# Deferring the transposed-probability and group evacuations on ScalarE and VectorE by one quarter in the software-pipelined batch body

A Trainium2 kernel in raw Bass, reviewed for correctness before it was run.

## The reference

~~~python
import numpy as np
import jax
import jax.numpy as jnp
def _softmax(x, axis=-1):
    return jax.nn.softmax(x, axis=axis)
def _gelu(x):
    return jax.nn.gelu(x, approximate=True)
def _silu(x):
    return jax.nn.silu(x)
def _sigmoid(x):
    return jax.nn.sigmoid(x)
def _layernorm(x, axis=-1, eps=1e-5):
    m = jnp.mean(x, axis=axis, keepdims=True)
    v = jnp.var(x, axis=axis, keepdims=True)
    return (x - m) / jnp.sqrt(v + eps)
def _scatter_add(tgt, idx, src, axis=0):
    return tgt.at[idx].add(src)
def _segment_sum(src, seg, n):
    return jax.ops.segment_sum(src, seg, n)
kernel_name = 'mk_adj_preln_d2_adj_512_a17071'
def setup_inputs(seed: int = 0):
    np.random.seed(seed)
    _w = jnp.asarray
    def _rec_inputs():
        import jax
        import jax.numpy as jnp
        _gk = jax.random.key(seed)
        x = -0.0002928 + 1 * jax.random.normal(jax.random.fold_in(_gk, 1), (32, 512, 512), jnp.float32)
        _a = jax.random.bernoulli(jax.random.fold_in(_gk, 2), 0.015625, (512, 512))
        _a = jnp.logical_or(_a, jnp.eye(512, dtype=bool))
        _af = _a.astype(jnp.float32)
        adj = _af
        return x, adj
    x, adj = _rec_inputs()
    def _L0_gnn_setup():
        import jax, jax.numpy as jnp
        import numpy as np
        B, N, D = (4, 2048, 512)
        H, HD = (8, 64)
        key = jax.random.key(seed)
        ks = jax.random.split(key, 6)
        x = jax.random.normal(ks[0], (B, N, D), dtype=jnp.float32)
        adj = (jax.random.uniform(ks[1], (N, N)) < 0.1).astype(jnp.float32)
        adj = jnp.maximum(adj, jnp.eye(N, dtype=jnp.float32))
        s = 0.02
        Wq = jax.random.normal(ks[2], (D, H * HD), dtype=jnp.float32) * s
        Wk = jax.random.normal(ks[3], (D, H * HD), dtype=jnp.float32) * s
        Wv = jax.random.normal(ks[4], (D, H * HD), dtype=jnp.float32) * s
        bq = jnp.zeros((H * HD,), dtype=jnp.float32)
        bk = jnp.zeros((H * HD,), dtype=jnp.float32)
        bv = jnp.zeros((H * HD,), dtype=jnp.float32)
        return {'x': x, 'adj': adj, 'Wq': Wq, 'bq': bq, 'Wk': Wk, 'bk': bk, 'Wv': Wv, 'bv': bv}
    _L0_gnn_all = _L0_gnn_setup()
    _L0_gnn_in = {k: v for k, v in _L0_gnn_all.items() if k in ('Wq', 'bq', 'Wk', 'bk', 'Wv', 'bv', )}
    del _L0_gnn_all
    def _L1_gnn_setup():
        import jax, jax.numpy as jnp
        import numpy as np
        B, N, F_IN, F_OUT = (16, 2048, 512, 512)
        key = jax.random.key(seed)
        k1, k2, k3 = jax.random.split(key, 3)
        x = jax.random.normal(k1, (B, N, F_IN), dtype=jnp.float32)
        adj = jax.random.uniform(k2, (N, N), dtype=jnp.float32)
        bound = np.sqrt(6.0 / F_OUT)
        weight = jax.random.uniform(k3, (F_IN, F_OUT), dtype=jnp.float32, minval=-bound, maxval=bound)
        bias = jnp.zeros((F_OUT,), dtype=jnp.float32)
        return {'x': x, 'adj': adj, 'weight': weight, 'bias': bias}
    _L1_gnn_all = _L1_gnn_setup()
    _L1_gnn_in = {k: v for k, v in _L1_gnn_all.items() if k in ('weight', 'bias', )}
    del _L1_gnn_all
    return {
        "x": x,
        "adj": adj,
        "L0_gnn_Wq": _L0_gnn_in["Wq"],
        "L0_gnn_bq": _L0_gnn_in["bq"],
        "L0_gnn_Wk": _L0_gnn_in["Wk"],
        "L0_gnn_bk": _L0_gnn_in["bk"],
        "L0_gnn_Wv": _L0_gnn_in["Wv"],
        "L0_gnn_bv": _L0_gnn_in["bv"],
        "L1_gnn_weight": _L1_gnn_in["weight"],
        "L1_gnn_bias": _L1_gnn_in["bias"],
    }
def reference(x, adj, L0_gnn_Wq, L0_gnn_bq, L0_gnn_Wk, L0_gnn_bk, L0_gnn_Wv, L0_gnn_bv, L1_gnn_weight, L1_gnn_bias):
    import jax
    import jax.numpy as jnp
    def _L0_gnn_ref(x, adj, Wq, bq, Wk, bk, Wv, bv):
        import jax, jax.numpy as jnp
        import numpy as np
        B, N, D = (4, 2048, 512)
        H, HD = (8, 64)
        b, n, _ = x.shape
        q = (x @ Wq + bq).reshape(b, n, H, HD)
        k = (x @ Wk + bk).reshape(b, n, H, HD)
        v = (x @ Wv + bv).reshape(b, n, H, HD)
        scores = jnp.einsum('bihd,bjhd->bhij', q, k) / jnp.sqrt(jnp.float32(HD))
        mask = jnp.where(adj == 0, jnp.float32(-1000000000.0), jnp.float32(0.0))
        scores = scores + mask[None, None, :, :]
        weights = jax.nn.softmax(scores, axis=-1)
        out = jnp.einsum('bhij,bjhd->bihd', weights, v)
        return out.reshape(b, n, H * HD)
    def _L1_gnn_ref(x, adj, weight, bias):
        import jax, jax.numpy as jnp
        import numpy as np
        B, N, F_IN, F_OUT = (16, 2048, 512, 512)
        deg = adj.sum(axis=1)
        deg_inv_sqrt = jnp.where(deg > 0, jax.lax.rsqrt(deg), 0.0)
        norm_adj = adj * deg_inv_sqrt[:, None] * deg_inv_sqrt[None, :]
        support = jnp.einsum('bni,io->bno', x, weight)
        output = jnp.einsum('nm,bmo->bno', norm_adj, support)
        return output + bias
    h = jnp.maximum(_layernorm(x, axis=-1), 0.0)
    x = x + _L0_gnn_ref(h, adj, L0_gnn_Wq, L0_gnn_bq, L0_gnn_Wk, L0_gnn_bk, L0_gnn_Wv, L0_gnn_bv)
    h = jnp.maximum(_layernorm(x, axis=-1), 0.0)
    x = x + _L1_gnn_ref(h, adj, L1_gnn_weight, L1_gnn_bias)
    return x
_drawn_inputs = setup_inputs
def setup_inputs(seed=0):
    import zlib
    import numpy as np
    out = dict(_drawn_inputs(seed))
    spreads = {'L0_gnn_bq': (0.0, 0.8),
     'L0_gnn_bk': (0.0, 0.8),
     'L0_gnn_bv': (0.0, 0.1),
     'L1_gnn_bias': (0.0, 0.1)}
    factors = {'L0_gnn_Wq': 8.0, 'L0_gnn_Wk': 8.0}
    for name, (base, spread) in spreads.items():
        noise = np.random.default_rng([zlib.crc32(name.encode()), seed]).standard_normal(out[name].shape)
        drawn = base * np.exp(spread * noise) if base else spread * noise
        out[name] = jnp.asarray(drawn.astype(out[name].dtype))
    for name, factor in factors.items():
        out[name] = (out[name] * factor).astype(out[name].dtype)
    return out
~~~

## The kernel before

This version passed the check below.

~~~python
from contextlib import ExitStack
import concourse.bass as bass
from concourse import mybir
BATCH, TOK, DIM = 32, 512, 512
HEADS, HD = 8, 64
P = 128
TB = TOK // P
CB = DIM // P
PAIRS = HEADS // 2
GB = HEADS * TB
EPS = 1e-5
HI, LO = 0, 1
TERMS = ((HI, HI), (HI, LO), (LO, HI))
SCALE = HD ** -0.5
MASKED = 1e9
F32 = mybir.dt.float32
F32R = mybir.dt.float32r
ALU = mybir.AluOpType
ACT = mybir.ActivationFunctionType
AX_X = mybir.AxisListType.X
PLAN = (
    (("K", 1, 0), ("Q", 1, 0)),
    (("K", 2, 0), ("Q", 2, 0)),
    (("V", 2, 0), ("V", 3, 0)),
    (("K", 3, 0), ("Q", 3, 0), ("G", 0, -1)),
    (("X", 0, 1), ("G", 1, -1), ("X", 1, 1), ("X", 2, 1), ("G", 2, -1), ("X", 3, 1)),
    (("G", 3, -1), ("K", 0, 1), ("Q", 0, 1)),
    (("L", 0, -1), ("L", 1, -1), ("L", 2, -1)),
    (("L", 3, -1), ("V", 0, 1), ("V", 1, 1)),
)
BEFORE = tuple(("X", c, 0) for c in range(CB)) + tuple(("A", m, 0) for m in range(TB)) + (
    ("K", 0, 0), ("Q", 0, 0), ("V", 0, 0), ("V", 1, 0))
AFTER = tuple(("G", i, -1) for i in range(CB)) + tuple(("L", n, -1) for n in range(TB))
def parts(group):
    return (None,) if group[0] in "XA" else tuple(range(4))
def quarters(first, last):
    run = [("V", 0, 0), ("V", 1, 0)]
    out = []
    for step in PLAN:
        mine = []
        for g in step:
            if (first and g[2] < 0) or (last and g[2] > 0):
                continue
            mine += [(g, len(run) % 2, run[-2], c, c == parts(g)[-1]) for c in parts(g)]
            run.append(g)
        out.append([mine[q * len(mine) // TB:(q + 1) * len(mine) // TB] for q in range(TB)])
    return out
def straight(names, before):
    run = list(before)
    out = []
    for g in names:
        out += [(g, len(run) % 2, run[-2], c, c == parts(g)[-1]) for c in parts(g)]
        run.append(g)
    return out
def gnn_layers(nc, x, adj, wq, bq, wk, bk, wv, bv, w1, b1, out):
    with ExitStack() as ctx:
        def sb(name, shape, dt=F32):
            return ctx.enter_context(nc.sbuf_tensor(name, shape, dt))
        def bank(name):
            return ctx.enter_context(nc.psum_tensor(name, [P, 512], F32))
        def sem(name):
            return ctx.enter_context(nc.semaphore(name))
        WK = sb("WK", [P, 2, CB, DIM], F32R)
        WQ = sb("WQ", [P, 2, CB, DIM], F32R)
        WV = sb("WV", [P, 2, CB, DIM], F32R)
        W1 = sb("W1", [P, 2, CB, DIM], F32R)
        AT = sb("AT", [P, 2, TB, TOK], F32R)
        mask = sb("mask", [P, TB, TOK])
        bv_rows = sb("bv_rows", [P, DIM])
        b1_rows = sb("b1_rows", [P, DIM])
        bk_cols = sb("bk_cols", [P, PAIRS])
        bq_cols = sb("bq_cols", [P, PAIRS])
        ident = sb("ident", [P, P])
        hn = sb("hn", [P, TB, DIM])
        hT = sb("hT", [P, 2, CB, TOK], F32R)
        QS = sb("QS", [P, 2, 2, TOK], F32R)
        KS = sb("KS", [P, 2, 2, 2, TOK], F32R)
        VS = sb("VS", [P, TB, HEADS, 2, HD], F32R)
        probs = sb("probs", [P, 2, TB, TOK])
        PT = sb("PT", [P, TB, 2, TOK], F32R)
        osum = sb("osum", [P, TB, P])
        acc = sb("acc", [P, TB, DIM])
        res = sb("res", [P, TB, DIM])
        H1 = sb("H1", [P, 2, CB, TB, P], F32R)
        nmin = sb("nmin", [P, HEADS, TB])
        sums = sb("sums", [P, HEADS, TB])
        half = sb("half", [P, TB])
        deg = sb("deg", [P, TB])
        dpos = sb("dpos", [P, TB])
        dis = sb("dis", [P, TB])
        ln = [dict(stats=sb(f"stats{n}", [P, TB, 6]), mv=sb(f"mv{n}", [P, TB, 2]),
                   var=sb(f"var{n}", [P, TB]), rstd=sb(f"rstd{n}", [P, TB])) for n in range(2)]
        score_bank = [bank(f"score_bank{i}") for i in range(2)]
        turn_bank = [bank(f"turn_bank{i}") for i in range(2)]
        group_bank = [bank(f"group_bank{i}") for i in range(2)]
        o_bank = [bank(f"o_bank{i}") for i in range(2)]
        x_loaded, acc_loaded = sem("x_loaded"), sem("acc_loaded")
        adj_loaded, cols_loaded, rows_loaded = sem("adj_loaded"), sem("cols_loaded"), sem("rows_loaded")
        wk_loaded, wq_loaded, wv_loaded, w1_loaded = (sem(f"w{n}_loaded") for n in "kqv1")
        k_doubled = sem("k_doubled")
        res_free = sem("res_free")
        consts_ready, ident_ready, w_hi, w_split = sem("consts_ready"), sem("ident_ready"), sem("w_hi"), sem("w_split")
        w_scaled, bq_scaled = sem("w_scaled"), sem("bq_scaled")
        deg_step, deg_pow, dis_ready, adj_scaled, mask_ready = (
            sem(n) for n in ("deg_step", "deg_pow", "dis_ready", "adj_scaled", "mask_ready"))
        psum_ready = {k: sem(f"{k}_psum") for k in "XAKQVGL"}
        hi_ready = {k: sem(f"{k}_hi") for k in "XAKQVG"}
        done = {k: sem(f"{k}_done") for k in "XAKQVGL"}
        dve_gate = sem("dve_gate")
        stats_done = [sem(f"stats_done{n}") for n in range(2)]
        moments_done = [sem(f"moments_done{n}") for n in range(2)]
        var_done = [sem(f"var_done{n}") for n in range(2)]
        rstd_done = [sem(f"rstd_done{n}") for n in range(2)]
        normed = [sem(f"normed{n}") for n in range(2)]
        h1_hi, h1_done = sem("h1_hi"), sem("h1_done")
        scores_ready, masked, exp_done = sem("scores_ready"), sem("masked"), sem("exp_done")
        turned, pt_hi, pt_done, pv_done = sem("turned"), sem("pt_hi"), sem("pt_done"), sem("pv_done")
        o_lower, o_done = sem("o_lower"), sem("o_done")
        o_turned, rsums_done, att_done, att_added = sem("o_turned"), sem("rsums_done"), sem("att_done"), sem("att_added")
        acc_biased, res_ready = sem("acc_biased"), sem("res_ready")
        def need(eng, s, count):
            if not isinstance(count, int) or count > 0:
                eng.wait_ge(s, count)
        def nth(group, b):
            kind, i, db = group
            return 4 * (b + db) + i + 1
        x_rows = x.rearrange("b (t p) d -> b p t d", p=P)
        out_rows = out.rearrange("b (t p) d -> b p t d", p=P)
        block = ctx.enter_context(nc.Block())
        @block.sync
        def _(sp):
            sp.dma_start(hn[:], x_rows[0]).then_inc(x_loaded, 16)
            sp.dma_start(probs[:, 0], wk.rearrange("(c p) n -> p c n", p=P)).then_inc(wk_loaded, 16)
            sp.dma_start(probs[:, 1], wq.rearrange("(c p) n -> p c n", p=P)).then_inc(wq_loaded, 16)
            sp.dma_start(bk_cols[:], bk.rearrange("(c p) -> p c", p=P), allow_slow_non_contiguous=True).then_inc(cols_loaded, 16)
            sp.dma_start(bq_cols[:], bq.rearrange("(c p) -> p c", p=P), allow_slow_non_contiguous=True).then_inc(cols_loaded, 16)
            sp.dma_start(mask[:], adj.rearrange("(t p) n -> p t n", p=P)).then_inc(adj_loaded, 16)
            sp.dma_start(acc[:], wv.rearrange("(c p) n -> p c n", p=P)).then_inc(wv_loaded, 16)
            sp.dma_start(res[:], w1.rearrange("(c p) n -> p c n", p=P)).then_inc(w1_loaded, 16)
            sp.dma_start(bv_rows[:], bv.partition_broadcast(P)).then_inc(rows_loaded, 16)
            sp.dma_start(b1_rows[:], b1.partition_broadcast(P)).then_inc(res_free, 16)
            def double_k(b, p):
                sp.wait_ge(done["K"], 4 * b + p + 1)
                sp.dma_start(KS[HD:P, p % 2, 0].bitcast(F32), KS[0:HD, p % 2, 0].bitcast(F32)).then_inc(k_doubled, 16)
                sp.dma_start(KS[0:HD, p % 2, 1].bitcast(F32), KS[HD:P, p % 2, 1].bitcast(F32)).then_inc(k_doubled, 16)
            def load_acc(b):
                need(sp, h1_done, TB * b)
                sp.dma_start(acc[:], x_rows[b]).then_inc(acc_loaded, 16)
            def store(b):
                for n in range(TB):
                    sp.wait_ge(done["L"], 4 * b + n + 1)
                    sp.dma_start(out_rows[b, :, n], res[:, n]).then_inc(res_free, 16)
            def batch(b, first=False, last=False):
                if not last:
                    sp.wait_ge(psum_ready["X"], CB * (b + 1))
                    sp.dma_start(hn[:], x_rows[b + 1]).then_inc(x_loaded, 16)
                double_k(b, 1)
                double_k(b, 2)
                if not first:
                    load_acc(b)
                double_k(b, 3)
                if not last:
                    double_k(b + 1, 0)
                if not first:
                    store(b - 1)
            sp.wait_ge(w_split, 3)
            load_acc(0)
            double_k(0, 0)
            batch(0, first=True)
            with sp.Fori(1, BATCH - 1) as b:
                batch(b)
            batch(BATCH - 1, last=True)
            store(BATCH - 1)
            sp.wait_ge(res_free, 16 + 16 * TB * BATCH)
        @block.tensor
        def _(pe):
            def product(psum, wide, moving, c, stop, cols=slice(0, 512)):
                for n, (l, r) in enumerate(TERMS):
                    mm = nc.tensor.matmul(psum[:, cols], wide(l), moving(r),
                                          start=(c == 0 and n == 0), stop=(stop and n == 2))
                return mm
            def piece(group, bank, before, c, ends, b):
                kind, i, db = group
                psum = group_bank[bank]
                if not c:
                    if before is not None:
                        pe.wait_ge(done[before[0]], nth(before, b))
                    if kind in "KQV":
                        pe.wait_ge(done["X"], CB * (b + db + 1))
                    elif kind == "X":
                        pe.wait_ge(normed[0], TB * (b + db + 1))
                    elif kind == "A":
                        pe.wait_ge(adj_scaled, 1)
                    elif kind == "G":
                        pe.wait_ge(h1_done, TB * (b + db + 1))
                    elif kind == "L":
                        pe.wait_ge(done["G"], CB * (b + db + 1))
                if kind in "KQ":
                    w = WK if kind == "K" else WQ
                    mm = product(psum, lambda s: w[:, s, c, P * i:P * i + P], lambda s: hT[:, s, c], c, ends)
                elif kind == "V":
                    j = 2 * (i % 2) + c // 2
                    cols = slice(256 * (c // 2), 256 * (c // 2) + 256)
                    for k in (2 * (c % 2), 2 * (c % 2) + 1):
                        mm = product(psum, lambda s: hT[:, s, k, P * j:P * j + P],
                                     lambda s: WV[:, s, k, 256 * (i // 2):256 * (i // 2) + 256], k, k == CB - 1, cols)
                elif kind == "G":
                    mm = product(psum, lambda s: H1[:, s, i, c], lambda s: AT[:, s, c], c, ends)
                elif kind == "L":
                    mm = product(psum, lambda s: H1[:, s, c, i], lambda s: W1[:, s, c], c, ends)
                else:
                    src = hn if kind == "X" else res
                    for t in range(TB):
                        mm = nc.tensor.transpose(psum[:, P * t:P * t + P], src[:, t, P * i:P * i + P], ident[:])
                if ends:
                    mm.then_inc(psum_ready[kind], 1)
            def scores(b, h, i):
                g, pair = GB * b + TB * h + i, h // 2
                if i == 0 and h % 2 == 0:
                    pe.wait_ge(done["Q"], PAIRS * b + pair + 1)
                    pe.wait_ge(k_doubled, 32 * (PAIRS * b + pair + 1))
                need(pe, exp_done, g - 1)
                for s in (HI, LO):
                    mm = nc.tensor.matmul(score_bank[i % 2][:], QS[:, pair % 2, h % 2, P * i:P * i + P],
                                          KS[:, pair % 2, h % 2, s], start=(s == HI), stop=(s == LO))
                mm.then_inc(scores_ready, 1)
            def turn(b, h, j):
                k = GB * b + TB * h + j
                if j == 0:
                    pe.wait_ge(exp_done, GB * b + TB * (h + 1))
                need(pe, pt_done, k - 1)
                for i in range(TB):
                    mm = nc.tensor.transpose(turn_bank[j % 2][:, P * i:P * i + P],
                                             probs[:, h % 2, i, P * j:P * j + P], ident[:])
                mm.then_inc(turned, 1)
            def weigh(b, h, j):
                k = GB * b + TB * h + j
                if j == 0:
                    if h % 2 == 0:
                        need(pe, o_done, HEADS * b + h - 1)
                    else:
                        need(pe, att_done, PAIRS * b + h // 2)
                    if h % 4 == 0:
                        pe.wait_ge(done["V"], 4 * b + 2 * (h // 4) + 2)
                pe.wait_ge(pt_done, k + 1)
                for s in (HI, LO):
                    mm = nc.tensor.matmul(o_bank[h % 2][:], VS[:, j, h].rearrange("p s d -> p (s d)"), PT[:, j, s],
                                          start=(j == 0 and s == HI), stop=(j == TB - 1 and s == LO))
                mm.then_inc(pv_done, 1)
            def turn_out(b, p):
                pe.wait_ge(o_done, HEADS * b + 2 * p + 2)
                for i in range(TB):
                    mm = nc.tensor.transpose(o_bank[1][:, P * i:P * i + P], osum[:, i], ident[:])
                mm.then_inc(o_turned, 1)
            def batch(b, first=False, last=False):
                todo = quarters(first, last)
                for h in range(HEADS):
                    for q in range(TB):
                        if h + 1 < HEADS:
                            scores(b, h + 1, q)
                        elif not last:
                            scores(b + 1, 0, q)
                        for part in todo[h][q]:
                            piece(*part, b)
                        turn(b, h, q)
                        if q > 1:
                            weigh(b, h, q - 2)
                        elif h > 0:
                            weigh(b, h - 1, q + 2)
                        elif not first:
                            weigh(b - 1, HEADS - 1, q + 2)
                        if q == 3 and h % 2 == 0:
                            if h > 0:
                                turn_out(b, h // 2 - 1)
                            elif not first:
                                turn_out(b - 1, PAIRS - 1)
            pe.wait_ge(ident_ready, 1)
            for part in straight(BEFORE, (None, None)):
                if part[0] in (("K", 0, 0), ("Q", 0, 0), ("V", 0, 0)):
                    pe.wait_ge(w_split, {"K": 1, "Q": 2, "V": 3}[part[0][0]])
                piece(*part, 0)
            for q in range(TB):
                scores(0, 0, q)
            pe.wait_ge(w_split, 4)
            pe.wait_ge(done["A"], TB)
            batch(0, first=True)
            with pe.Fori(1, BATCH - 1) as b:
                batch(b)
            batch(BATCH - 1, last=True)
            weigh(BATCH - 1, HEADS - 1, TB - 2)
            weigh(BATCH - 1, HEADS - 1, TB - 1)
            turn_out(BATCH - 1, PAIRS - 1)
            for part in straight(AFTER, (("L", 2, -2), ("L", 3, -2))):
                piece(*part, BATCH)
        @block.scalar
        def _(act):
            def split_hi(w, raw, s, count):
                act.wait_ge(s, count)
                nc.scalar.copy(w[:, HI], raw).then_inc(w_hi, 1)
            def group_hi(group, bank, before, c, ends, b):
                kind, i, db = group
                psum = group_bank[bank]
                if kind == "L" or not ends:
                    return
                act.wait_ge(psum_ready[kind], nth(group, b))
                if kind in "KQ":
                    need(act, scores_ready, 2 * TB * (PAIRS * (b + db) + i - 1))
                    for e in range(2):
                        rows = slice(HD * e, HD * e + HD)
                        to = KS[rows, i % 2, e, HI] if kind == "K" else QS[rows, i % 2, e]
                        cols = bk_cols if kind == "K" else bq_cols
                        last = nc.scalar.activation(to, psum[rows, :], ACT.Identity, bias=cols[rows, i:i + 1])
                elif kind == "V":
                    need(act, pv_done, GB * (b + db - 1) + GB // 2 * (i // 2 + 1))
                    j, h = 2 * (i % 2), HEADS // 2 * (i // 2)
                    last = nc.scalar.copy(VS[:, j:j + 2, h:h + 4, HI],
                                          psum[:].rearrange("p (j h d) -> p j h d", j=2, d=HD))
                elif kind == "X":
                    last = nc.scalar.activation(hT[:, HI, i], psum[:], ACT.Relu)
                elif kind == "G":
                    last = nc.scalar.copy(H1[:, HI, i].rearrange("p t n -> p (t n)"), psum[:])
                elif kind == "A":
                    last = nc.scalar.mul(AT[:, HI, i], psum[:], dis[:, i:i + 1])
                last.then_inc(hi_ready[kind], 1)
            def exponent(b, h, i):
                g = GB * b + TB * h + i
                act.wait_ge(masked, g + 1)
                if i == 0:
                    need(act, turned, TB * (HEADS * b + h - 1))
                nc.scalar.activation(probs[:, h % 2, i], score_bank[i % 2][:], ACT.Exp, scale=-1.0,
                                     bias=nmin[:, h, i:i + 1], accum_out=sums[:, h, i:i + 1]).then_inc(exp_done, 1)
            def pt_hi_part(b, h, j):
                k = GB * b + TB * h + j
                act.wait_ge(turned, k + 1)
                need(act, pv_done, k - 3)
                nc.scalar.copy(PT[:, j, HI], turn_bank[j % 2][:]).then_inc(pt_hi, 1)
            def o_lower_half(b, h):
                act.wait_ge(pv_done, GB * b + TB * (h + 1))
                need(act, att_added, PAIRS * b + h // 2)
                rows = slice(HD * (h % 2), HD * (h % 2) + HD)
                nc.scalar.copy(osum[rows].rearrange("p i n -> p (i n)"), o_bank[h % 2][HD:P, :]).then_inc(o_lower, 1)
            def h1_hi_part(b, t):
                act.wait_ge(normed[1], TB * b + t + 1)
                nc.scalar.activation(H1[:, HI, :, t], acc[:, t].rearrange("p (c n) -> p c n", n=P),
                                     ACT.Relu).then_inc(h1_hi, 1)
            def batch(b, first=False, last=False):
                todo = quarters(first, last)
                for h in range(HEADS):
                    for q in range(TB):
                        if q == 2:
                            if h > 0:
                                o_lower_half(b, h - 1)
                            elif not first:
                                o_lower_half(b - 1, HEADS - 1)
                        if h + 1 < HEADS:
                            exponent(b, h + 1, q)
                        elif not last:
                            exponent(b + 1, 0, q)
                        for part in todo[h][q]:
                            group_hi(*part, b)
                        pt_hi_part(b, h, q)
                        if not first and (h, q) == (2, 2):
                            h1_hi_part(b - 1, 0)
                            h1_hi_part(b - 1, 1)
                        if not first and (h, q) == (2, 3):
                            h1_hi_part(b - 1, 2)
                            h1_hi_part(b - 1, 3)
            split_hi(WK, probs[:, 0], wk_loaded, 16)
            split_hi(WQ, probs[:, 1], w_scaled, 1)
            split_hi(WV, acc[:], wv_loaded, 16)
            split_hi(W1, res[:], w1_loaded, 16)
            act.wait_ge(bq_scaled, 1)
            act.wait_ge(cols_loaded, 32)
            act.wait_ge(dis_ready, 1)
            for part in straight(BEFORE, (None, None)):
                group_hi(*part, 0)
            act.wait_ge(w_split, 2)
            for q in range(TB):
                exponent(0, 0, q)
            batch(0, first=True)
            with act.Fori(1, BATCH - 1) as b:
                batch(b)
            batch(BATCH - 1, last=True)
            o_lower_half(BATCH - 1, HEADS - 1)
            for t in range(TB):
                h1_hi_part(BATCH - 1, t)
            for part in straight(AFTER, (("L", 2, -2), ("L", 3, -2))):
                group_hi(*part, BATCH)
        @block.vector
        def _(dve):
            def split_lo(w, raw, count):
                dve.wait_ge(w_hi, count)
                nc.vector.tensor_tensor(w[:, LO], raw, w[:, HI].bitcast(F32), ALU.subtract).then_inc(w_split, 1)
            def group_lo(group, bank, before, c, ends, b):
                kind, i, db = group
                psum = group_bank[bank]
                if not ends:
                    return
                if kind == "L":
                    dve.wait_ge(psum_ready["L"], nth(group, b))
                    last = nc.vector.tensor_tensor(res[:, i], psum[:], res[:, i], ALU.add)
                else:
                    dve.wait_ge(hi_ready[kind], nth(group, b))
                if kind in "KQ":
                    for e in range(2):
                        rows, other = slice(HD * e, HD * e + HD), slice(HD * (1 - e), HD * (1 - e) + HD)
                        hi = KS[rows, i % 2, e, HI] if kind == "K" else QS[rows, i % 2, e]
                        lo = KS[rows, i % 2, e, LO] if kind == "K" else QS[other, i % 2, e]
                        cols = bk_cols if kind == "K" else bq_cols
                        last = nc.vector.scalar_tensor_tensor(lo, psum[rows, :], cols[rows, i:i + 1],
                                                              hi.bitcast(F32), ALU.add, ALU.subtract)
                elif kind == "V":
                    j, h = 2 * (i % 2), HEADS // 2 * (i // 2)
                    last = nc.vector.tensor_tensor(VS[:, j:j + 2, h:h + 4, LO],
                                                   psum[:].rearrange("p (j h d) -> p j h d", j=2, d=HD),
                                                   VS[:, j:j + 2, h:h + 4, HI].bitcast(F32), ALU.subtract)
                elif kind == "X":
                    last = nc.vector.scalar_tensor_tensor(hT[:, LO, i], psum[:], 0.0, hT[:, HI, i].bitcast(F32),
                                                          ALU.max, ALU.subtract)
                elif kind == "G":
                    last = nc.vector.tensor_tensor(H1[:, LO, i].rearrange("p t n -> p (t n)"), psum[:],
                                                   H1[:, HI, i].rearrange("p t n -> p (t n)").bitcast(F32),
                                                   ALU.subtract)
                elif kind == "A":
                    last = nc.vector.scalar_tensor_tensor(AT[:, LO, i], psum[:], dis[:, i:i + 1],
                                                          AT[:, HI, i].bitcast(F32), ALU.mult, ALU.subtract)
                last.then_inc(done[kind], 1)
            def mask_scores(b, h, i):
                dve.wait_ge(scores_ready, GB * b + TB * h + i + 1)
                nc.vector.sem_inc(dve_gate, 1)
                nc.vector.tensor_tensor_reduce(score_bank[i % 2][:], score_bank[i % 2][:], mask[:, i], 1.0, 3.4e38,
                                               ALU.add, ALU.min, nmin[:, h, i:i + 1]).then_inc(masked, 1)
            def pt_lo_part(b, h, j):
                dve.wait_ge(pt_hi, GB * b + TB * h + j + 1)
                nc.vector.tensor_tensor(PT[:, j, LO], turn_bank[j % 2][:], PT[:, j, HI].bitcast(F32),
                                        ALU.subtract).then_inc(pt_done, 1)
            def o_add(b, h):
                dve.wait_ge(o_lower, HEADS * b + h + 1)
                rows = slice(HD * (h % 2), HD * (h % 2) + HD)
                both = osum[rows].rearrange("p i n -> p (i n)")
                nc.vector.tensor_tensor(both, o_bank[h % 2][0:HD, :], both, ALU.add).then_inc(o_done, 1)
            def invert_sums(b, p):
                dve.wait_ge(exp_done, 2 * TB * (PAIRS * b + p + 1))
                nc.vector.reciprocal(sums[:, 2 * p:2 * p + 2], sums[:, 2 * p:2 * p + 2]).then_inc(rsums_done, 1)
            def normalise_out(b, p):
                dve.wait_ge(rsums_done, PAIRS * b + p + 1)
                dve.wait_ge(o_turned, PAIRS * b + p + 1)
                nc.vector.tensor_tensor(
                    osum[:].rearrange("p i (h d) -> p i h d", d=HD),
                    o_bank[1][:].rearrange("p (i h d) -> p i h d", i=TB, d=HD),
                    sums[:, 2 * p:2 * p + 2].rearrange("p h i -> p i h").unsqueeze(3).to_broadcast([P, TB, 2, HD]),
                    ALU.mult).then_inc(att_done, 1)
            def ln_stats(n, b, src, t):
                nc.vector.bn_stats(ln[n]["stats"][:, t], src[:, t]).then_inc(stats_done[n], 1)
            def ln_moments(n, b):
                for t in range(TB):
                    if t == 0:
                        dve.wait_ge(stats_done[n], TB * (b + 1))
                        nc.vector.sem_inc(dve_gate, 1)
                    nc.vector.bn_aggr(ln[n]["mv"][:, t], ln[n]["stats"][:, t]).then_inc(moments_done[n], 1)
                dve.wait_ge(moments_done[n], TB * (b + 1))
                nc.vector.tensor_scalar(ln[n]["var"][:], ln[n]["mv"][:, :, 1], EPS, None, ALU.add).then_inc(var_done[n], 1)
            def ln_apply(n, b, src):
                dve.wait_ge(rstd_done[n], b + 1)
                for t in range(TB):
                    nc.vector.tensor_scalar(src[:, t], src[:, t], ln[n]["mv"][:, t, 0:1], ln[n]["rstd"][:, t:t + 1],
                                            ALU.subtract, ALU.mult).then_inc(normed[n], 1)
            def h1_lo_part(b, t):
                dve.wait_ge(h1_hi, TB * b + t + 1)
                nc.vector.scalar_tensor_tensor(H1[:, LO, :, t], acc[:, t].rearrange("p (c n) -> p c n", n=P), 0.0,
                                               H1[:, HI, :, t].bitcast(F32), ALU.max, ALU.subtract).then_inc(h1_done, 1)
            def batch(b, first=False, last=False):
                todo = quarters(first, last)
                for h in range(HEADS):
                    for q in range(TB):
                        if h + 1 < HEADS:
                            mask_scores(b, h + 1, q)
                        elif not last:
                            mask_scores(b + 1, 0, q)
                        if q == 2:
                            if h > 0:
                                o_add(b, h - 1)
                            elif not first:
                                o_add(b - 1, HEADS - 1)
                        if h % 2 == 1 and (h > 1 or not first):
                            bb, p = (b, h // 2 - 1) if h > 1 else (b - 1, PAIRS - 1)
                            if q == 0:
                                invert_sums(bb, p)
                                normalise_out(bb, p)
                        for part in todo[h][q]:
                            group_lo(*part, b)
                        pt_lo_part(b, h, q)
                        if not first:
                            ln_x1(b - 1, h, q)
                        if not last:
                            ln_x(b + 1, h, q)
            def ln_x1(b, h, q):
                if (h, q) == (1, 2):
                    dve.wait_ge(att_added, PAIRS * (b + 1))
                    ln_stats(1, b, acc, 0)
                    ln_stats(1, b, acc, 1)
                if (h, q) == (1, 3):
                    ln_stats(1, b, acc, 2)
                    ln_stats(1, b, acc, 3)
                if (h, q) == (2, 0):
                    ln_moments(1, b)
                if (h, q) == (2, 1):
                    dve.wait_ge(res_ready, b + 1)
                    ln_apply(1, b, acc)
                if (h, q) == (2, 2):
                    h1_lo_part(b, 0)
                    h1_lo_part(b, 1)
                if (h, q) == (2, 3):
                    h1_lo_part(b, 2)
                    h1_lo_part(b, 3)
            def ln_x(b, h, q):
                if (h, q) == (0, 0):
                    dve.wait_ge(x_loaded, 16 * (b + 1))
                if h == 0:
                    ln_stats(0, b, hn, q)
                if (h, q) == (1, 0):
                    ln_moments(0, b)
                if (h, q) == (3, 1):
                    ln_apply(0, b, hn)
            nc.vector.memset(half[:], -0.5).then_inc(consts_ready, 1)
            dve.wait_ge(x_loaded, 16)
            for t in range(TB):
                ln_stats(0, 0, hn, t)
            ln_moments(0, 0)
            dve.wait_ge(wq_loaded, 16)
            nc.vector.tensor_scalar(probs[:, 1], probs[:, 1], -SCALE, None, ALU.mult).then_inc(w_scaled, 1)
            dve.wait_ge(cols_loaded, 32)
            nc.vector.tensor_scalar(bq_cols[:], bq_cols[:], -SCALE, None, ALU.mult).then_inc(bq_scaled, 1)
            dve.wait_ge(adj_loaded, 16)
            nc.vector.tensor_reduce(deg[:], mask[:], AX_X, ALU.add).then_inc(deg_step, 1)
            dve.wait_ge(deg_step, 1)
            nc.vector.tensor_scalar(dpos[:], deg[:], 0.0, None, ALU.is_gt).then_inc(deg_step, 1)
            dve.wait_ge(deg_step, 2)
            nc.vector.tensor_scalar(deg[:], deg[:], 1.1754944e-38, None, ALU.max).then_inc(deg_step, 1)
            ln_apply(0, 0, hn)
            split_lo(WK, probs[:, 0], 1)
            split_lo(WQ, probs[:, 1], 2)
            split_lo(WV, acc[:], 3)
            split_lo(W1, res[:], 4)
            dve.wait_ge(deg_pow, 1)
            nc.vector.tensor_tensor(dis[:], dis[:], dpos[:], ALU.mult).then_inc(dis_ready, 1)
            dve.wait_ge(dis_ready, 1)
            dve.wait_ge(w_split, 4)
            for t in range(TB):
                last = nc.vector.tensor_scalar(res[:, t], mask[:, t], dis[:, t:t + 1], None, ALU.mult)
            last.then_inc(adj_scaled, 1)
            dve.wait_ge(adj_scaled, 1)
            nc.vector.tensor_scalar(mask[:], mask[:], 0.0, MASKED, ALU.is_equal, ALU.mult).then_inc(mask_ready, 1)
            for part in straight(BEFORE, (None, None)):
                group_lo(*part, 0)
            dve.wait_ge(mask_ready, 1)
            for q in range(TB):
                mask_scores(0, 0, q)
            batch(0, first=True)
            with dve.Fori(1, BATCH - 1) as b:
                batch(b)
            batch(BATCH - 1, last=True)
            o_add(BATCH - 1, HEADS - 1)
            invert_sums(BATCH - 1, PAIRS - 1)
            normalise_out(BATCH - 1, PAIRS - 1)
            dve.wait_ge(att_added, PAIRS * BATCH)
            for t in range(TB):
                ln_stats(1, BATCH - 1, acc, t)
            ln_moments(1, BATCH - 1)
            dve.wait_ge(res_ready, BATCH)
            ln_apply(1, BATCH - 1, acc)
            for t in range(TB):
                h1_lo_part(BATCH - 1, t)
            for part in straight(AFTER, (("L", 2, -2), ("L", 3, -2))):
                group_lo(*part, BATCH)
        @block.gpsimd
        def _(pool):
            def rstd(n, b):
                pool.wait_ge(var_done[n], b + 1)
                nc.gpsimd.tensor_tensor(ln[n]["rstd"][:], ln[n]["var"][:], half[:], ALU.pow).then_inc(rstd_done[n], 1)
            def add_bv(b):
                pool.wait_ge(acc_loaded, 16 * (b + 1))
                nc.gpsimd.tensor_tensor(acc[:], acc[:], bv_rows[:].unsqueeze(1).to_broadcast([P, TB, DIM]),
                                        ALU.add).then_inc(acc_biased, 1)
            def add_attention(b, p):
                pool.wait_ge(att_done, PAIRS * b + p + 1)
                if p == 0:
                    pool.wait_ge(acc_biased, b + 1)
                cols = slice(P * p, P * p + P)
                nc.gpsimd.tensor_tensor(acc[:, :, cols], acc[:, :, cols], osum[:], ALU.add).then_inc(att_added, 1)
            def add_bias(b):
                pool.wait_ge(att_added, PAIRS * (b + 1))
                pool.wait_ge(res_free, 16 + 16 * TB * b)
                nc.gpsimd.tensor_tensor(res[:], acc[:], b1_rows[:].unsqueeze(1).to_broadcast([P, TB, DIM]),
                                        ALU.add).then_inc(res_ready, 1)
            def batch(b, first=False, last=False):
                if not first:
                    add_attention(b - 1, PAIRS - 1)
                    add_bias(b - 1)
                    rstd(1, b - 1)
                    add_bv(b)
                add_attention(b, 0)
                if not last:
                    rstd(0, b + 1)
                add_attention(b, 1)
                add_attention(b, 2)
            nc.gpsimd.memset(ident[:], 0.0).then_inc(consts_ready, 1)
            pool.wait_ge(consts_ready, 2)
            nc.gpsimd.affine_select(out=ident[:], in_=ident[:], compare_op=ALU.not_equal, fill=1.0, base=0,
                                    pattern=[[-1, P]], channel_multiplier=1).then_inc(ident_ready, 1)
            rstd(0, 0)
            pool.wait_ge(deg_step, 3)
            nc.gpsimd.tensor_tensor(dis[:], deg[:], half[:], ALU.pow).then_inc(deg_pow, 1)
            pool.wait_ge(rows_loaded, 16)
            add_bv(0)
            batch(0, first=True)
            with pool.Fori(1, BATCH - 1) as b:
                batch(b)
            batch(BATCH - 1, last=True)
            add_attention(BATCH - 1, PAIRS - 1)
            add_bias(BATCH - 1)
            rstd(1, BATCH - 1)
_INS = ['x', 'adj', 'L0_gnn_Wq', 'L0_gnn_bq', 'L0_gnn_Wk', 'L0_gnn_bk', 'L0_gnn_Wv', 'L0_gnn_bv',
        'L1_gnn_weight', 'L1_gnn_bias']
def kernel(**inputs):
    import numpy as _np
    import concourse.bacc as _bacc
    from concourse import mybir as _mybir
    from concourse.bass_utils import run_bass_kernel_spmd as _run
    nc = _bacc.Bacc("TRN2", target_bir_lowering=False, num_devices=1, dynamic_dma_scratch_size=512)
    arrays, args = {}, []
    for name in _INS:
        a = _np.ascontiguousarray(inputs[name])
        arrays[f"in_{name}_dram"] = a
        args.append(nc.dram_tensor(f"in_{name}_dram", a.shape, _mybir.dt.from_np(a.dtype), kind="ExternalInput").ap())
    out = nc.dram_tensor("out_dram", (BATCH, TOK, DIM), _mybir.dt.float32, kind="ExternalOutput").ap()
    gnn_layers(nc, *args, out)
    r = _run(nc, [arrays], core_ids=[0])
    return r.results[0]["out_dram"]
~~~

## The change

The change takes the evacuation of each quarter's transposed probabilities and group-matmul results out of that quarter and runs it in the following one. VectorE can then serve the next quarter's `mask_scores` without first evacuating the current quarter's pieces and transposes. A helper, `previous`, names the parts left over from the preceding quarter, including those carried across a head or a batch. Short epilogues after the last batch drain what remains.

~~~diff
--- before.py
+++ after.py
@@ -44,8 +44,12 @@
             mine += [(g, len(run) % 2, run[-2], c, c == parts(g)[-1]) for c in parts(g)]
             run.append(g)
         out.append([mine[q * len(mine) // TB:(q + 1) * len(mine) // TB] for q in range(TB)])
     return out
+def previous(todo, h, q, first):
+    if (h, q) == (0, 0):
+        return [] if first else [(("V", 1, 0), 1, None, 3, True)]
+    return todo[h][q - 1] if q else todo[h - 1][TB - 1]
 def straight(names, before):
     run = list(before)
     out = []
     for g in names:
@@ -351,15 +355,20 @@
                             if h > 0:
                                 o_lower_half(b, h - 1)
                             elif not first:
                                 o_lower_half(b - 1, HEADS - 1)
+                        if q > 0:
+                            pt_hi_part(b, h, q - 1)
+                        elif h > 0:
+                            pt_hi_part(b, h - 1, TB - 1)
+                        elif not first:
+                            pt_hi_part(b - 1, HEADS - 1, TB - 1)
+                        for part in previous(todo, h, q, first):
+                            group_hi(*part, b)
                         if h + 1 < HEADS:
                             exponent(b, h + 1, q)
                         elif not last:
                             exponent(b + 1, 0, q)
-                        for part in todo[h][q]:
-                            group_hi(*part, b)
-                        pt_hi_part(b, h, q)
                         if not first and (h, q) == (2, 2):
                             h1_hi_part(b - 1, 0)
                             h1_hi_part(b - 1, 1)
                         if not first and (h, q) == (2, 3):
@@ -380,8 +389,9 @@
             batch(0, first=True)
             with act.Fori(1, BATCH - 1) as b:
                 batch(b)
             batch(BATCH - 1, last=True)
+            pt_hi_part(BATCH - 1, HEADS - 1, TB - 1)
             o_lower_half(BATCH - 1, HEADS - 1)
             for t in range(TB):
                 h1_hi_part(BATCH - 1, t)
             for part in straight(AFTER, (("L", 2, -2), ("L", 3, -2))):
@@ -476,8 +486,14 @@
                         if h + 1 < HEADS:
                             mask_scores(b, h + 1, q)
                         elif not last:
                             mask_scores(b + 1, 0, q)
+                        if q > 0:
+                            pt_lo_part(b, h, q - 1)
+                        elif h > 0:
+                            pt_lo_part(b, h - 1, TB - 1)
+                        elif not first:
+                            pt_lo_part(b - 1, HEADS - 1, TB - 1)
                         if q == 2:
                             if h > 0:
                                 o_add(b, h - 1)
                             elif not first:
@@ -486,11 +502,10 @@
                             bb, p = (b, h // 2 - 1) if h > 1 else (b - 1, PAIRS - 1)
                             if q == 0:
                                 invert_sums(bb, p)
                                 normalise_out(bb, p)
-                        for part in todo[h][q]:
+                        for part in previous(todo, h, q, first):
                             group_lo(*part, b)
-                        pt_lo_part(b, h, q)
                         if not first:
                             ln_x1(b - 1, h, q)
                         if not last:
                             ln_x(b + 1, h, q)
@@ -559,8 +574,10 @@
             batch(0, first=True)
             with dve.Fori(1, BATCH - 1) as b:
                 batch(b)
             batch(BATCH - 1, last=True)
+            group_lo(("L", 3, -1), 1, None, 3, True, BATCH - 1)
+            pt_lo_part(BATCH - 1, HEADS - 1, TB - 1)
             o_add(BATCH - 1, HEADS - 1)
             invert_sums(BATCH - 1, PAIRS - 1)
             normalise_out(BATCH - 1, PAIRS - 1)
             dve.wait_ge(att_added, PAIRS * BATCH)
~~~

## The check

The check is the build for the chip, then a run in the instruction-level simulator with its race detector on. The run must end, and the outputs must be finite and agree with the reference within bounds. The ways it can end:

A. it passes
B. a data race: two accesses to the same memory (SBUF, PSUM or DRAM) that nothing orders, a PSUM bank conflict among them
C. a semaphore race: a wait that different increments can meet, or an increment or clear that is not ordered with a wait and can change what the wait sees
D. deadlock or hang: instructions wait on each other for ever, whether the build finds the cycle, the simulator stops, or the run times out
E. NaN or inf turns up in an output or on the way
F. wrong values: finite, but they differ from the reference by more than the check allows
G. a read of memory that was never written or still holds another tile's data, or an access out of bounds
H. the build refuses the kernel: no space, an operand or instruction that the hardware rules do not allow, or a check of the builder such as low-precision accumulation
I. the chip stops the program with an error

## The review, before the run

Write a slot as (h, q). In each slot PE runs `scores(b, h + 1, q)`, then `todo[h][q]`, then `turn`, then `weigh`. After the change ACT runs pt_hi of the previous slot, group_hi of the previous slot, then `exponent(b, h + 1, q)`. DVE runs `mask_scores(b, h + 1, q)` first, then pt_lo of the previous slot, and group_lo of the previous slot last. The two engines therefore defer in different orders: ACT drains old work before new scores, DVE after.

**Least trusted place: `done["Q"]` against `mask_scores` on DVE.** `scores` for an even head at i == 0 waits with `pe.wait_ge(done["Q"], PAIRS * b + pair + 1)`. Only DVE's `group_lo` increments that semaphore. Each projection must therefore finish on DVE before the `mask_scores` of the head that needs it.

- Pair 1: `PLAN[0]` is K1, Q1, which makes eight parts at two per quarter. Q1's ending part is the eighth, in `todo[0][3]`. Its group_lo used to run in DVE slot (0,3). It now runs in slot (1,0) through `previous(todo, 1, 0)`, after `mask_scores(b, 2, 0)` of that slot.
- PE slot (1,0) begins with `scores(b, 2, 0)`. In batch 0 it waits for `done["Q"]` >= 2. The prologue's Q0 gave 1, and the second increment is the deferred group_lo.
- DVE slot (1,0) begins with `mask_scores(0, 2, 0)`, which waits for `scores_ready` >= 9. PE has issued eight score tiles and is held on `done["Q"]`.
- ACT gets through pt_hi(0,3) and group_hi(Q1), because `psum_ready["Q"]` is already 2. It then stops in `exponent(0, 2, 0)` on `masked` >= 9, which comes from the same stuck DVE instruction.

PE waits for DVE's later instruction, and DVE waits for PE. Each queue runs in program order, and no other engine increments either semaphore, so the cycle cannot open.

**Nothing fails earlier, in slots (0,0) to (0,3).**
- `scores(0,1,q)` needs `exp_done` >= 3, 4, 5, 6. The last two come from `exponent(1,0)` and `exponent(1,1)` in ACT slots (0,0) and (0,1).
- `turn(0,0,2)` needs `pt_done` >= 1 and `turn(0,0,3)` needs 2. Deferred pt_lo supplies them in DVE slots (0,1) and (0,2).
- `weigh(0,0,0)` needs `pt_done` >= 1 and `done["V"]` >= 2. Both are met.
- K1 ends in `todo[0][1]`, so its group_lo is in slot (0,2) and `double_k(0, 1)` can proceed.

**Other projections have slack.** Q2 ends at (1,3), drains at (2,0) and is wanted at (3,0). Q3 drains no later than (4,0) and is wanted at (5,0). The next batch's Q0 drains at (6,0) and is wanted at (7,0). Only pair 1 has no spare slot.

**Buffers.**
- `turn_bank` reuse is guarded by `need(pe, pt_done, k - 1)`.
- `PT` reuse is guarded by `pv_done` >= k - 3.
- `group_bank` reuse is guarded by `done[before[0]]`.
- `score_bank` reuse is guarded by `exp_done` >= g - 1.

These guards name the consuming instruction, so moving it adds delay without removing order. ACT and DVE reads of one bank stay ordered by `pt_hi` and `hi_ready`.

**Carry-over bookkeeping.** V1 is the last group of a batch. Its bank index is 25 % 2 = 1 in the loop and 17 % 2 = 1 in the first batch, matching the literal 1 in `previous`. Its count, `nth` = 4b + 2, is the same whether named (V,1,+1) in one batch or (V,1,0) in the next. The final `L3` is also in bank 1, and `group_lo(("L", 3, -1), 1, None, 3, True, BATCH - 1)` drains it. ACT skips `L`, so it needs no match.

**Shapes, dtypes, numerics.** No instruction's operands change, so nothing new arises for the build rules, NaN or accuracy.

Chances: A 2%, B 1%, C 1%, D 94%, E 0.3%, F 0.7%, G 0.3%, H 0.5%, I 0.2%.

Forecast: D

## The result

The version deadlocked.

~~~text
DeadlockException: Deadlock detected!
simulate(): machine quiescent with 5 timeline(s) still parked — deadlock:
  core 0 I-2697: parked on SemWait { wait: SyncWait { sync_type: semaphore, id: 156, ant_name: Some("masked"), wait_mode: sem_ge_imm, wait_value: Some(9), wait_reg: None }, receive_overhead_ns: 4 }
  core 0 I-3702: parked on SemWait { wait: SyncWait { sync_type: semaphore, id: 155, ant_name: Some("scores_ready"), wait_mode: sem_ge_imm, wait_value: Some(9), wait_reg: None }, receive_overhead_ns: 11 }
  core 0 I-413: parked on SemWait { wait: SyncWait { sync_type: semaphore, id: 138, ant_name: Some("Q_done"), wait_mode: sem_ge_imm, wait_value: Some(2), wait_reg: None }, receive_overhead_ns: 12 }
  core 0 I-4688: parked on SemWait { wait: SyncWait { sync_type: semaphore, id: 166, ant_name: Some("att_done"), wait_mode: sem_ge_imm, wait_value: Some(1), wait_reg: None }, receive_overhead_ns: 8 }
  core 0 I-73: parked on SemWait { wait: SyncWait { sync_type: semaphore, id: 137, ant_name: Some("K_done"), wait_mode: sem_ge_imm, wait_value: Some(3), wait_reg: None }, receive_overhead_ns: 0 }
  Core 0: DVE waits for PE, PE waits for DVE.
  The program has branches, so an instruction said to be still to come may never run.
  Core 0: DVE is stuck at I-3702 (EventSemaphore, just before kernel.py:441): scores_ready (Sem155) is 8 and must be >= 9. PE I-415 (Matmult, kernel.py:228) would add 1, but comes 2 instructions after I-413, where PE is stuck; 87 more instructions would add to it.
  Core 0: PE is stuck at I-413 (EventSemaphore, just before kernel.py:228): Q_done (Sem138) is 1 and must be >= 2. DVE I-3708 (TensorScalarPtr, kernel.py:420) would add 1, but comes 5 instructions after I-3702, where DVE is stuck; 10 more instructions would add to it.
  Core 0: SP is stuck at I-73 (DMACopy, kernel.py:148): K_done (Sem137) is 2 and must be >= 3. DVE I-3731 (TensorScalarPtr, kernel.py:420) would add 1, but comes 22 instructions after I-3702, where DVE is stuck; 9 more instructions would add to it.
  Core 0: ACT is stuck at I-2697 (EventSemaphore, just before kernel.py:334): masked (Sem156) is 8 and must be >= 9. DVE I-4841 (ISA, kernel.py:441) would add 1, but comes 2 instructions after I-3702, where DVE is stuck; 87 more instructions would add to it.
  Core 0: PL is stuck at I-4688 (EventSemaphore, just before kernel.py:607): att_done (Sem166) is 0 and must be >= 1. DVE I-3773 (TensorTensor, kernel.py:458) would add 1, but comes 53 instructions after I-3702, where DVE is stuck; 11 more instructions would add to it.
~~~

## The repair

A later version passed the same check. Against the failing version:

~~~diff
--- before.py
+++ after.py
@@ -19,13 +19,13 @@
 ACT = mybir.ActivationFunctionType
 AX_X = mybir.AxisListType.X
 PLAN = (
-    (("K", 1, 0), ("Q", 1, 0)),
+    (("K", 1, 0), ("Q", 1, 0), ("V", 2, 0)),
     (("K", 2, 0), ("Q", 2, 0)),
-    (("V", 2, 0), ("V", 3, 0)),
-    (("K", 3, 0), ("Q", 3, 0), ("G", 0, -1)),
-    (("X", 0, 1), ("G", 1, -1), ("X", 1, 1), ("X", 2, 1), ("G", 2, -1), ("X", 3, 1)),
-    (("G", 3, -1), ("K", 0, 1), ("Q", 0, 1)),
-    (("L", 0, -1), ("L", 1, -1), ("L", 2, -1)),
+    (("V", 3, 0), ("G", 0, -1)),
+    (("K", 3, 0), ("Q", 3, 0), ("X", 0, 1), ("G", 1, -1)),
+    (("X", 1, 1), ("G", 2, -1), ("X", 2, 1), ("G", 3, -1), ("X", 3, 1)),
+    (("L", 0, -1), ("K", 0, 1), ("Q", 0, 1)),
+    (("L", 1, -1), ("L", 2, -1)),
     (("L", 3, -1), ("V", 0, 1), ("V", 1, 1)),
 )
 BEFORE = tuple(("X", c, 0) for c in range(CB)) + tuple(("A", m, 0) for m in range(TB)) + (
@@ -45,10 +45,12 @@
             run.append(g)
         out.append([mine[q * len(mine) // TB:(q + 1) * len(mine) // TB] for q in range(TB)])
     return out
-def previous(todo, h, q, first):
+def ended_before(todo, h, q, first):
     if (h, q) == (0, 0):
         return [] if first else [(("V", 1, 0), 1, None, 3, True)]
-    return todo[h][q - 1] if q else todo[h - 1][TB - 1]
+    return (todo[h][q - 1] if q else todo[h - 1][TB - 1])[-1:]
+def ended_within(todo, h, q):
+    return todo[h][q][:-1]
 def straight(names, before):
     run = list(before)
     out = []
@@ -362,16 +364,18 @@
                             pt_hi_part(b, h - 1, TB - 1)
                         elif not first:
                             pt_hi_part(b - 1, HEADS - 1, TB - 1)
-                        for part in previous(todo, h, q, first):
+                        for part in ended_before(todo, h, q, first):
                             group_hi(*part, b)
                         if h + 1 < HEADS:
                             exponent(b, h + 1, q)
                         elif not last:
                             exponent(b + 1, 0, q)
-                        if not first and (h, q) == (2, 2):
+                        for part in ended_within(todo, h, q):
+                            group_hi(*part, b)
+                        if not first and (h, q) == (2, 0):
                             h1_hi_part(b - 1, 0)
                             h1_hi_part(b - 1, 1)
-                        if not first and (h, q) == (2, 3):
+                        if not first and (h, q) == (2, 1):
                             h1_hi_part(b - 1, 2)
                             h1_hi_part(b - 1, 3)
             split_hi(WK, probs[:, 0], wk_loaded, 16)
@@ -503,29 +507,28 @@
                             if q == 0:
                                 invert_sums(bb, p)
                                 normalise_out(bb, p)
-                        for part in previous(todo, h, q, first):
+                        for part in ended_before(todo, h, q, first):
+                            group_lo(*part, b)
+                        for part in ended_within(todo, h, q):
                             group_lo(*part, b)
                         if not first:
                             ln_x1(b - 1, h, q)
                         if not last:
                             ln_x(b + 1, h, q)
             def ln_x1(b, h, q):
+                if (h, q) == (1, 1):
+                    dve.wait_ge(att_added, PAIRS * (b + 1))
+                    for t in range(TB):
+                        ln_stats(1, b, acc, t)
                 if (h, q) == (1, 2):
-                    dve.wait_ge(att_added, PAIRS * (b + 1))
-                    ln_stats(1, b, acc, 0)
-                    ln_stats(1, b, acc, 1)
+                    ln_moments(1, b)
                 if (h, q) == (1, 3):
-                    ln_stats(1, b, acc, 2)
-                    ln_stats(1, b, acc, 3)
-                if (h, q) == (2, 0):
-                    ln_moments(1, b)
-                if (h, q) == (2, 1):
                     dve.wait_ge(res_ready, b + 1)
                     ln_apply(1, b, acc)
-                if (h, q) == (2, 2):
+                if (h, q) == (2, 0):
                     h1_lo_part(b, 0)
                     h1_lo_part(b, 1)
-                if (h, q) == (2, 3):
+                if (h, q) == (2, 1):
                     h1_lo_part(b, 2)
                     h1_lo_part(b, 3)
             def ln_x(b, h, q):
@@ -535,7 +538,7 @@
                     ln_stats(0, b, hn, q)
                 if (h, q) == (1, 0):
                     ln_moments(0, b)
-                if (h, q) == (3, 1):
+                if (h, q) == (3, 0):
                     ln_apply(0, b, hn)
             nc.vector.memset(half[:], -0.5).then_inc(consts_ready, 1)
             dve.wait_ge(x_loaded, 16)
~~~

## Which parts matter

Each of these was run through the same check:

- only the part of the repair at lines 22 to 28 (from `(("K", 1, 0), ("Q", 1, 0)),`) of the failing version: deadlocked, as before
- only the part of the repair at lines 513 to 538 (from `if (h, q) == (1, 2):`) of the failing version: deadlocked, as before
- the repair without its part at lines 22 to 28 (from `(("K", 1, 0), ("Q", 1, 0)),`) of the failing version: deadlocked, as before
- the repair without its part at lines 371 to 374 (from `if not first and (h, q) == (2, 2):`) of the failing version: deadlocked, as before
- the repair without its part at lines 513 to 538 (from `if (h, q) == (1, 2):`) of the failing version: deadlocked, as before

## Why

Write a slot as (h, q). The stop is in batch 0, slot (1, 0).

**Code order.** On PE, slot (1,0) opens with `scores(b, h + 1, q)`, here `scores(0, 2, 0)`. Before its matmuls stands `pe.wait_ge(done["Q"], PAIRS * b + pair + 1)`, which asks for 2.

On DVE, the same slot opens with `mask_scores(0, 2, 0)`, waiting for `scores_ready` >= 9. After it come `pt_lo_part(b, h - 1, TB - 1)` and then `for part in previous(todo, h, q, first):` with `group_lo`.

**Where Q1 falls.** `(("K", 1, 0), ("Q", 1, 0))` gives eight parts, two per quarter. Q1's ending part is the eighth, in `todo[0][3]`. The earlier version ran its `group_lo` in slot (0,3). `previous(todo, 1, 0)` moves it to slot (1,0), behind `mask_scores`.

**The cycle.** `done["Q"]` is 1 from Q0 in the prologue. `scores_ready` is 8, four tiles each for heads 0 and 1. PE waits for DVE's later `group_lo`, and DVE waits for PE's held matmul. The tool says so: I-3708 "comes 5 instructions after I-3702, where DVE is stuck", and I-415 "comes 2 instructions after I-413, where PE is stuck".

The other three engines are downstream of DVE. ACT wants `masked` >= 9 in `exponent(0, 2, 0)`, SP wants `K_done` >= 3 in `double_k(0, 2)`, and GpSimd wants `att_done` >= 1.

**What removes it.** The new first row of `PLAN` adds `("V", 2, 0)`, making twelve parts, three per quarter. Q1 now ends as the eighth of twelve, in `todo[0][2]`, and is not the last part there. `ended_within` drains it in slot (0,2), two slots before PE needs it. That is a cure: the increment now precedes the wait that depends on it. The runs agree that it is needed, since the repair without the `PLAN` part deadlocked.

**Why `PLAN` alone deadlocked.** The stopping points of the part runs are not printed, so this comes from the code. The new plan moves G0 up to head 2, starting in `todo[2][2]` in later batches. G0 needs `pe.wait_ge(h1_done, TB * (b + db + 1))`. The old `ln_x1` issues the last two `h1_lo_part` calls in DVE slot (2,3), behind a `mask_scores` that needs PE's slot (2,3). That is a second cycle, from batch 1 on.

Lines 513 to 538 move those calls to (2,0) and (2,1), and the repair without them deadlocked. That run does not single out this cycle: by reading, ACT's `h1_hi_part` moved to (2,0) would already wait for `normed[1]` from `ln_apply` in DVE slot (2,1), behind a `pt_lo_part` that needs ACT's slot (2,1). Those lines alone keep the old plan, so the original cycle stands.

Lines 371 to 374 move the matching `h1_hi_part` calls to (2,0) and (2,1). Left at (2,2) and (2,3), they sit behind an `exponent` that needs later DVE slots, while DVE waits for `h1_hi` at (2,0). The ACT loop over `ended_within` is inserted directly before line 371. If that tested part includes it, removing it also leaves K1 and Q1 without their `group_hi`, and DVE stops in batch 0, at K1 in slot (0,1). The runs do not say which of the two happened.

**Not settled.** No run isolates the split of `previous` into `ended_before` and `ended_within`. With the new plan, whole deferral would put Q1's `group_lo` in slot (0,3), still in time, so by reading the split is not what breaks the first cycle (the run of the `PLAN` part alone has this order, but its stopping point is not printed). Moving `ln_apply` from (3,1) to (3,0) is tested only together with the `ln_x1` moves. By reading it plays no part in either cycle.

## On a chip

By the code the chip would hang too: PE and DVE each wait on a semaphore that only a later instruction in the other's queue raises, so it would end in an execution timeout. This rests on the code and on the Trainium skill's "Debugging Trainium Hangs", which lists unsatisfiable semaphore waits as a cause of hangs; no chip run is shown.

## The review in hindsight

The review was right, in both letter and cause. The deciding step was counting where Q1's last part lands: "Q1's ending part is the eighth, in `todo[0][3]`", then seeing that its `group_lo` "now runs in slot (1,0) through `previous(todo, 1, 0)`, after `mask_scores(b, 2, 0)` of that slot". Set against PE's `done["Q"]` >= 2 at the head of the same slot, that closes the loop.

Its numbers match the tool: `Q_done` 1 against 2, `scores_ready` 8 against 9, and ACT held on `masked` >= 9. It also said `double_k(0, 1)` can proceed, which fits SP being stuck one step later at `K_done` >= 3.

It checked slots (0,0) to (0,3) for an earlier stop and the other projections for slack, and so showed that pair 1 is the tight case. No real flaw appears.

## What to carry to other kernels

When work is deferred by one pipeline stage, list every semaphore it raises. For each, check that no instruction now ahead of it in the same queue depends, through another engine, on that very increment.

Count the parts per slot to find where each producer ends; a group that ends in the last slot before its consumer has no room to be deferred behind a wait on that consumer's output.

When a schedule table is changed to restore slack, recheck the other inputs of every group that moved. Here the new plan alone still deadlocked, and so did the repair without its layer-norm moves.
